# A change to a kernel

A Trainium2 kernel in Tile. Each change is traced through the code before it is run; then its result is given, and at the end why.

## The inputs

The reference program's inputs, by name, type and shape:

~~~text
x: float32 [2, 2048, 512]
ctx_1024: float32 [2, 77, 512]
mask_BxS2_ff1: float32 [2, 77]
g_xattn: float32 [2]
g_ffn: float32 [2]
L0_xattn_Wq: float32 [512, 512]
L0_xattn_bq: float32 [512]
L0_xattn_Wk: float32 [512, 512]
L0_xattn_bk: float32 [512]
L0_xattn_Wv: float32 [512, 512]
L0_xattn_bv: float32 [512]
L0_xattn_Wo: float32 [512, 512]
L0_xattn_bo: float32 [512]
L0_ffn_rhs: float32 [512, 512]
L1_xattn_Wq: float32 [1024, 512]
L1_xattn_Wk: float32 [1024, 512]
L1_xattn_Wv: float32 [1024, 512]
L1_xattn_Wo: float32 [512, 1024]
L1_xattn_bo: float32 [512]
L1_ffn_prototypes: float32 [32, 512]
L1_ffn_B: float32 [32, 16, 512]
L1_ffn_A: float32 [32, 512, 16]
L1_ffn_bias: float32 [32, 512]
L1_ffn_temp: float32 []
~~~

## The kernel

This version passes the check below. Parts that the changes do not touch are left out, as marked.

~~~python
import math
from contextlib import ExitStack
import numpy as np
import concourse.bacc as bacc
import concourse.bass as bass
import concourse.tile as tile
from concourse import bass_isa, bass_utils, mybir
from concourse._compat import with_exitstack
F16 = mybir.dt.float16
F32 = mybir.dt.float32
I32 = mybir.dt.int32
AF = mybir.ActivationFunctionType
ALU = mybir.AluOpType
AX = mybir.AxisListType
PSUM = bass.MemoryType.PSUM
DRAM = bass.MemoryType.DRAM
P = 128
D = 512
NB = 2
T = 2048
S = 77
H = 16
FL = H * S
NBLK = 10
FLP = NBLK * P
LO = FLP - P
MID = LO + FLP - FL
NT = NB * T // P
TPB = T // P
NE = 32
EPS = 1e-5
MAGIC = 12582912.0
LN15 = 15.0 * math.log(2.0)
BIG = 32768.0
G1 = [(0, 6), (6, 12), (12, 16)]
def blk_heads(b):
    lo = b * P
    hi = min(lo + P, FL) - 1
    return lo // S, hi // S + 1
def blk_rows(b):
    return min(P, FL - b * P)
class Unit:
    def __init__(self, base, begin=()):
        self.base, self.begin = base, tuple(begin)
class Life:
    def __init__(self, n, unit):
        self.n, self.unit, self.ops = n, unit, []
class Virt:
    def __init__(self, life, v, chain=()):
        self.life, self.v, self.chain = life, v, chain
    def real(self):
        x = self.life.unit.base
        for f, a, k in self.chain:
            x = getattr(x, f)(*a, **k)
        return x
    def _do(self, f, *a, **k):
        return Virt(self.life, getattr(self.v, f)(*a, **k), self.chain + ((f, a, k),))
    def __getitem__(self, i):
        return self._do("__getitem__", i)
    def rearrange(self, *a, **k):
        return self._do("rearrange", *a, **k)
    def unsqueeze(self, *a):
        return self._do("unsqueeze", *a)
    def broadcast_to(self, *a):
        return self._do("broadcast_to", *a)
    def bitcast(self, *a):
        return self._do("bitcast", *a)
    def __getattr__(self, n):
        return getattr(self.v, n)
def real(v):
    return v.real() if isinstance(v, Virt) else v
class Clock:
    HOP = 0.0
    hot = False
    slack, infl = 0.0, 1.0
    SAME = {"PE": 0.0, "DVE": 0.127, "ACT": 0.143, "POOL": 0.096, "DMA": 0.0}
    OTHER = {"PE": 0.2, "DVE": 0.15, "ACT": 0.15, "POOL": 0.09, "DMA": 0.0}
    def __init__(self):
        self.free = {e: [[0.0, 1e9]] for e in ("PE", "DVE", "ACT", "POOL", "PORT")}
        self.acc, self.end, self.prog, self.warm, self.floor, self.dmas = {}, 0.0, [], 3.4, 0.0, []
        self.ops, self.last, self.log = [], [], []
        self.all, self.units, self.needs = [], {}, {}
    def life(self, cls, unit):
        f = Life(len(self.all), unit)
        f.cls = cls
        self.all.append(f)
        return Virt(f, unit.base)
    def touched(self, ap):
        n, lo, hi, p0, p1 = self.span(ap)
        return [a[6] for q in self.acc.get(n, ()) for a in q if lo < a[1] and hi > a[0]]
    @staticmethod
    def span(ap):
        d = list(ap.ap)
        size = 2 if ap.dtype == F16 else 4
        off, p0, p1 = ap.offset, 0, 1
        if ap.space != DRAM:
            row, n = d.pop(0)
            p0, off = divmod(off, row)
            p1 = p0 + n
        return ap.tensor.name, off * size, (off + sum((n - 1) * s for s, n in d) + 1) * size, p0, p1
    def busy(self, t):
        return max([a[4] for q in self.acc.get(t.tensor.name, ()) for a in q], default=0.0)
    def when(self, ap):
        n, lo, hi, p0, p1 = self.span(ap)
        return max([a[4] for q in self.acc.get(n, ()) for a in q if lo < a[1] and hi > a[0]], default=0.0)
    def ready(self, me, rd, wr, deps=None, acc=None):
        t, acc = self.floor, self.acc if acc is None else acc
        for sp, w in [(s, False) for s in rd] + [(s, True) for s in wr]:
            n, slo, shi, sp0, sp1 = sp
            qs = acc.get(n, ())
            for q in qs if w else qs[:1]:
                for lo, hi, p0, p1, e, g, i in q:
                    if lo < shi and hi > slo and p0 < sp1 and p1 > sp0:
                        hop = self.SAME[g] if g == me else self.OTHER[g] + self.HOP
                        if e + hop > t:
# ... lines 116 to 119 left out
    def spans(self, me, reads, writes):
        rd, wr = [self.span(v) for v in reads], [self.span(v) for v in writes]
        return rd, [(wr[0][0], 0, 2048, 0, P)] if me == "PE" else wr
    @staticmethod
    def own(views, spans):
        return [(f"~{v.life.n}", *s[1:]) if isinstance(v, Virt) else s for v, s in zip(views, spans)]
    def probe(self, stages, reads, writes):
        eng, cost, port = stages[0]
        t = self.ready(eng, *self.spans(eng, reads, writes))
        return self.fit(self.free, eng, t, cost, port)[1] + cost
    def queue(self, t, issue, move):
        q = self.dmas
        i = len(q)
        while i and q[i - 1][0] >= t:
            i -= 1
        while True:
            h = max(t, q[i - 1][0] + q[i - 1][1] if i else 0.0)
            d = max(h + issue[1] + issue[2], q[i - 1][3] if i else 0.0)
            if i == len(q) or (h + issue[1] <= q[i][0] and d + move[1] <= q[i][2]):
                break
            i += 1
# ... lines 141 to 143 left out
    def seek(gaps, t, cost):
        i = len(gaps) - 1
        while i and gaps[i - 1][1] >= t + cost:
            i -= 1
        while max(gaps[i][0], t) + cost > gaps[i][1]:
            i += 1
        return i, max(gaps[i][0], t)
    def fit(self, free, me, t, cost, port):
        while True:
            i, f = self.seek(free[me], t, cost)
            if not port:
                return [(me, i)], f
            j, g = self.seek(free["PORT"], f, cost)
            if g <= f:
                return [(me, i), ("PORT", j)], f
            t = g
    @staticmethod
    def take(gaps, i, first, cost):
        s, e = gaps[i]
        gaps[i : i + 1] = [g for g in ([s, first], [first + cost, e]) if g[1] - g[0] > 0.03]
    def place(self, order, edges, back):
        n = len(self.ops)
        start, end, eng = [0.0] * n, [0.0] * n, [""] * n
        free, self.dmas, warm, sel = {e: [[0.0, 1e9]] for e in ("PE", "DVE", "ACT", "POOL", "PORT")}, [], 3.4, self.sel
        same, other = self.SAME, {e: v + self.HOP for e, v in self.OTHER.items()}
        for i in order:
            alts = self.ops[i][0]
            st = alts[0][0]
            pre = edges[i]
            if len(st) > 1:
                t = 0.0
                for j in pre:
                    g = eng[j]
                    e = end[j] + other[g] if not back else end[j] + other["DMA"]
                    if e > t:
                        t = e
                if back:
                    (a, ca, ga), (b, cb, gb) = st
                    start[i], end[i] = self.queue(t + gb, (b, cb, ga), (a, ca, 0.0))
                else:
                    start[i], end[i] = self.queue(t, *st)
                eng[i] = "DMA"
                continue
            best = None
            for k, (st, late, _) in enumerate(alts):
                me, cost, port = st[0]
                t = 0.0
                for j in pre:
                    g = eng[j]
                    e = end[j] + (same[me] if g == me else other[me] if back else other[g])
                    if e > t:
                        t = e
                gaps = free[me]
                if me == "PE" and not back:
                    if t > gaps[-1][0] + 2.0:
                        warm = t + 3.4
                    if max(gaps[-1][0], t) < warm and not self.hot:
                        cost *= 2
                q, f = self.fit(free, me, t, cost, port)
                v = f + cost + late * cost
                if best is None or v < best[0]:
                    best = (v, k, me, q, f, cost)
            _, sel[i], me, q, f, cost = best
            for g, k in q:
                self.take(free[g], k, f, cost)
            start[i], end[i], eng[i] = f, f + cost, me
        return start, end
    def chains(self, start, end):
        more, by = {}, {}
        for f in self.all:
            by.setdefault(id(f.unit), []).append((min(start[i] for i in f.ops), f.n, f))
        for us in self.units.values():
            for u in us:
                q = sorted(by.get(id(u), ()))
                if q:
                    for i in u.begin:
                        for j in q[0][2].first:
                            more.setdefault(j, set()).add(i)
                for (_, _, f), (_, _, g) in zip(q, q[1:]):
                    for i in f.final:
                        for j in g.first:
                            more.setdefault(j, set()).add(i)
        return more
    def share(self, start, end):
        for c, us in self.units.items():
            at = {id(u): max([end[i] for i in u.begin], default=0.0) for u in us}
            fs = sorted(((min(start[i] for i in f.ops), f.n, f) for f in self.all if f.cls == c))
            for t, _, f in fs:
                u = min(us, key=lambda u: at[id(u)])
                if at[id(u)] > t:
                    return False
                f.unit = u
                at[id(u)] = max(end[i] for i in f.ops)
        return True
    def refine(self, rounds):
        n = len(self.ops)
        self.sel = [0] * n
        base = [set(d) for _, d in self.ops]
        for f in self.all:
            mine = set(f.ops)
            f.first = [i for i in f.ops if not base[i] & mine]
            into = {j for i in f.ops for j in base[i]}
            f.final = [i for i in f.ops if i not in into]
        last = self.last
        start = [q[0] for q in self.prog]
        best = (1e9,)
        for r in range(rounds):
            old = [f.unit for f in self.all]
            if r and not self.share(start, last):
                for f, u in zip(self.all, old):
                    f.unit = u
            more = self.chains(start, last)
            pred = [list(d | more.get(i, set())) for i, d in enumerate(base)]
            succ = [[] for _ in range(n)]
            for i, d in enumerate(pred):
                for j in d:
                    succ[j].append(i)
            order = sorted(range(n), key=lambda i: (-last[i], -i))
            _, me = self.place(order, succ, True)
            order = sorted(range(n), key=lambda i: (-me[i], i))
            start, last = self.place(order, pred, False)
            best = min(best, (max(last), len(self.log), start, list(self.sel), [f.unit for f in self.all]))
            self.log.append(max(last))
        for f, u in zip(self.all, best[4]):
            f.unit = u
        return best[0], best[2], best[3]
    def add(self, fn, stages, reads, writes, order, alts=None):
        alts = [([(e, c * (1.0 if e == "PE" else self.infl), g) for e, c, g in s], late, f)
                for s, late, f in alts or [(stages, 0.0, fn)]]
        stages = alts[0][0]
        me = stages[-1][0]
# ... lines 275 to 278 left out
        self.ready(me, vr, vw, deps, self.needs)
        if len(stages) > 1:
            first, t = self.queue(t, *stages)
        else:
            eng, cost, port = stages[0]
            gaps = self.free[eng]
            if eng == "PE":
                s = gaps[-1][0]
                if t > s + 2.0:
                    self.warm = t + 3.4
                if max(s, t) < self.warm and not self.hot:
                    cost *= 2
            at, first = self.fit(self.free, eng, t, cost, port)
            for g, k in at:
                self.take(self.free[g], k, first, cost)
                if len(self.free[g]) > 80:
                    del self.free[g][0]
            t = first + cost
        i = len(self.prog)
        for f in {v.life for v in reads + writes if isinstance(v, Virt)}:
            f.ops.append(i)
        for acc, ss in ((self.acc, (rd, wr)), (self.needs, (vr, vw))):
            for sp, w in [(s, False) for s in ss[0]] + [(s, True) for s in ss[1]]:
                q = acc.setdefault(sp[0], ([], []))
                if w:
                    for k in range(2):
                        q[k][:] = [a for a in q[k] if not (sp[1] <= a[0] and a[1] <= sp[2] and sp[3] <= a[2] and a[3] <= sp[4])]
                q[0 if w else 1].append((*sp[1:], t, me, i))
        self.ops.append((alts, deps))
        self.last.append(t)
        self.end = max(self.end, t)
        self.prog.append((first, len(self.prog), fn, order, stages[0][:2]))
def _cols(ap):
    n = 1
    for s in ap.shape[1:]:
        n *= s
    return n
class Engine:
    def __init__(self, e, name, clock):
        self.e, self.name, self.clock = e, name, clock
    def __getattr__(self, op):
        f = getattr(self.e, op)
        def call(*a, **k):
            outs, ins = self.parts(a, k)
            self.clock.add(lambda: f(*map(real, a), **{n: real(v) for n, v in k.items()}), self.stages(op, outs, ins, ALU.pow in a), ins, outs, self.name)
        return call
    @staticmethod
    def parts(a, k):
        aps = [v for v in a if hasattr(v, "tensor")]
        kws = {n: v for n, v in k.items() if hasattr(v, "tensor")}
        outs = [kws.pop(n) for n in ("out", "accum_out") if n in kws]
        if "out" not in k and aps:
            outs.insert(0, aps.pop(0))
        return outs, aps + list(kws.values())
    def stages(self, op, outs, ins, power=False):
        o = outs[0]
        n = _cols(o)
        if "dma" in op:
            tr = "transpose" in op
            b = n * o.shape[0] * (2 if o.dtype == F16 else 4)
            run = min(list(v.ap)[-1][1] * (2 if v.dtype == F16 else 4) for v in (o, ins[0]))
            return [("HWDGE", 0.62 if tr else 0.45, 0.65),
                    ("DMA", 0.875e-3 * n if tr else b / (300e3 if run >= 512 else 150e3),
                     (1.4 if tr else 1.7) + self.clock.slack)]
        nm = self.name
        if nm == "PE":
            f32 = ins[0].dtype == F32
            return [(nm, max((4 if f32 else 1) * n * 0.4167e-3 + 0.0037, 1.75e-3 * _cols(ins[0]) if f32 else 0.027), 0.0)]
        ni = max([n] + [_cols(v) for v in ins])
        ptr = sum(1 for v in ins[1:] if _cols(v) == 1)
        ps = any(v.space == PSUM for v in ins)
        if nm == "ACT":
            return [(nm, 0.095 + ni * 0.833e-3 + 0.093 * (ptr + (len(outs) > 1)) - 0.045 * ps, 0.0)]
        inner = [v for v in ins if v.space != PSUM and _cols(v) > 1]
        if nm == "DVE":
            c, two = 1.04e-3, o.space != PSUM and not ps and n > 1
            fast = op in ("tensor_copy", "tensor_scalar")
            if fast and two:
                c = 0.52e-3
            if op == "memset":
                c = 0.52e-3 if o.dtype == F16 else 1.04e-3
            if op == "reciprocal":
                c = 6.25e-3
            port = (fast and two) or (op in ("tensor_tensor", "scalar_tensor_tensor") and len(inner) > 1)
            return [(nm, 0.08 + ni * c + 0.06 * ptr + 0.05 * ps, float(port))]
        if op == "partition_all_reduce":
            return [(nm, 0.6 + ni * 6.3e-3, 1.0)]
        bc = any(s == 0 for v in ins for s, _ in list(v.ap)[1:])
        c = (1.66e-3 if bc else 1.9e-3 if o.dtype == F16 else 2.08e-3) if op == "tensor_tensor" else (0.82e-3 if o.dtype == F16 else 0.86e-3) if op == "memset" else 0.9e-3
        b = 0.46 + 0.17 * n if power else 0.26
        return [(nm, b + ni * c, float(op != "memset"))]
def first_of(choices, *a):
    alts = []
    for e, op, late in choices:
        outs, ins = e.parts(a, {})
        st = e.stages(op, outs, ins)
        alts.append((st, late, lambda f=getattr(e.e, op): f(*map(real, a))))
    c = e.clock
    best = min(range(len(alts)), key=lambda i: c.probe(alts[i][0], ins, outs) + alts[i][1] * alts[i][0][0][1])
    st, late, fn = alts.pop(best)
    alts.insert(0, (st, late, fn))
    c.add(fn, st, ins, outs, choices[best][0].name, alts)
@with_exitstack
def flamingo(ctx: ExitStack, tc: tile.TileContext, I, out):
    nc = tc.nc
    opt = dict(first=(11, 10, 3, 4, 3),carve=('uuuu', 'utt'),bufs=(11, 11, 4, 5, 4, 2),pol=(9, 0, 0.2, 0, -0.5),pr=(10, 0, 5, 5, 0, 0, 0, 0),keep=5,bias=(1,0.6,1),win=-1,bonus=(0, 0, 0, -2),load='wk0 wv0 wk1_0 wq0 wk1_1 wo0 rhs wv1_1 wq1_1 wq1_0 wv1_0 wo1_0 wo1_1 At Bt',l1=1,res=(0, 1),ref=8,lat=(.05,.1,1),whole=(6,1,1,0,0))
    opt.update(I.get("_opt", {}))
    ck = Clock()
    ck.hot = opt.get("hot", False)
    ck.HOP, ck.slack, ck.infl = opt.get("lat", (0.18, 0.0, 1.0))
    V, SC, G, PE, SY = (Engine(e, n, ck) for e, n in (
        (nc.vector, "DVE"), (nc.scalar, "ACT"), (nc.gpsimd, "POOL"), (nc.tensor, "PE"), (nc.sync, "SP")))
    bias_ = opt.get("bias", (0.0, 0.0, 0.0))
    def tt(*a):
        first_of(((V, "tensor_tensor", bias_[0]), (G, "tensor_tensor", 0.0)), *a)
    def cpy(*a):
        first_of(((V, "tensor_copy", bias_[1]), (SC, "copy", 0.0)), *a)
    def zero(t):
        first_of(((V, "memset", bias_[2]), (G, "memset", 0.0)), t, 0.0)
    cp = ctx.enter_context(tc.tile_pool(name="cp", bufs=1))
    pp = ctx.enter_context(tc.tile_pool(name="pp", bufs=1))
    dr = ctx.enter_context(tc.tile_pool(name="dr", bufs=1, space=DRAM))
    psp = ctx.enter_context(tc.tile_pool(name="psp", bufs=1, space=PSUM))
    banks = [psp.tile([P, 512], F32, tag=f"bank{i}", name=f"bank{i}") for i in range(8)]
    dvb = banks.pop()
    banks = [Unit(b) for b in banks]
    ck.units["bank"] = list(banks)
    def ct(name, shape, dt=F32):
        return cp.tile(shape, dt, tag=name, name=name)
    def mm(but=None):
        t = min((b for b in banks if but is None or b is not but.life.unit), key=lambda b: ck.busy(b.base))
        banks.remove(t)
        banks.append(t)
        return ck.life("bank", t)
    slots, LIVES = {}, ("u", "E", "pp", "pt")
    gone = []
    def slot_pool(tag, shape, dt, n):
        slots[tag] = {"free": [], "shape": shape, "dt": dt, "left": n, "n": 0}
    def acq(tag, keep=0):
        r = slots[tag]
        while r["left"] + len(r["free"]) <= keep:
            yield False
        if r["left"]:
            r["left"] -= 1
            r["n"] += 1
            t = cp.tile(r["shape"], r["dt"], tag=f"{tag}_{r['n']}", name=f"{tag}_{r['n']}")
# ... lines 425 to 427 left out
        elif tag in LIVES:
            t = min(r["free"], key=lambda u: ck.when(u.base))
            r["free"].remove(t)
        else:
            t = min(r["free"], key=ck.when)
            r["free"] = [q for q in r["free"] if q is not t]
            return t
        return ck.life(tag, t)
    def add(tag, t, begin=()):
        n_ = len(ck.prog)
        if tag == "pp":
            V.memset(t[:, FL:], 0.0)
        u = Unit(t, list(begin) + list(range(n_, len(ck.prog))))
        ck.units.setdefault(tag, []).append(u)
        return u
    def rel(tag, t):
        slots[tag]["free"].append(t.life.unit if tag in LIVES else t)
    def carve(t, tags):
        flat = t.rearrange("p a n -> p (a n)")
        o = 0
        for g in tags:
            g = {"u": "u", "E": "E", "p": "pp", "t": "pt"}[g]
            n = {"u": D, "E": FL, "pp": FLP // 2, "pt": FLP // 2}[g]
            v = flat[:, o : o + n]
            o += n
            begin = ck.touched(v)
            if g == "pp":
                v = f16v(v)
            elif g == "pt":
                v = f16v(v).rearrange("p (a n) -> p a n", n=P)
            slots[g]["free"].append(add(g, v, begin))
    def until(*names):
        while not all(sw.get(n) for n in names):
            yield False
    def f16v(t):
        return t.bitcast(F16)
    nx, nu, ne, npp, npt, nw = opt.get("bufs", (10, 17, 4, 4, 6, 4))
    n1 = opt.get("first", (10, 8, 4, 2, 2))
    for tag, shape, dt, n in (("x", [P, D], F32, n1[0]), ("u", [P, D], F32, n1[1]), ("E", [P, FL], F32, n1[2]),
                              ("pp", [P, FLP], F16, n1[3]), ("pt", [P, NBLK, P], F16, n1[4]),
                              ("W", [P, 4, D], F32, nw)):
        slot_pool(tag, shape, dt, n)
    def split(h, l, src, scale):
        SC.activation(h, src, AF.Copy, scale=scale)
        V.scalar_tensor_tensor(l, src, scale, h, ALU.mult, ALU.subtract)
    sw = {"l1": 0}
    done = {"x": 0, "L0": 0, "L1": 0}
    mhalf = ct("mhalf", [P, 2])
    V.memset(mhalf, -0.5)
    phalf = ct("phalf", [P, 2])
    V.memset(phalf, 0.5)
    magic = ct("magic", [P, 1])
    V.memset(magic, MAGIC)
    unmagic = ct("unmagic", [P, 1])
    V.memset(unmagic, -MAGIC)
    mx = ct("mx", [P, 18 + P])
    cb = ct("cb", [8, P])
    V.memset(mx, 0.0)
    ipad = pp.tile([P, 320], F16, tag="ipad", name="ipad")
    V.memset(ipad, 0.0)
    G.affine_select(out=ipad[:, 96:224], in_=ipad[:, 96:224], compare_op=ALU.not_equal, fill=1.0,
                    base=0, pattern=[[-1, P]], channel_multiplier=1)
    eye = pp.tile([P, P], F32, tag="eye", name="eye")
    V.tensor_copy(eye, ipad[:, 96:224])
    ctxT = pp.tile([P, 4, NB, S], F32, tag="ctxT", name="ctxT")
    SY.dma_start(out=ctxT, in_=I["ctxT"].rearrange("(k p) b s -> p k b s", p=P))
    cols = ct("cols", [P, 16])
    SY.dma_start(out=cols, in_=I["cols"])
    bq, bk, bv, bo1 = (cols[:, i : i + 4] for i in range(0, 16, 4))
    row = pp.tile([P, D + NB * S + 5], F32, tag="row", name="row")
    mk = row[:, D : D + NB * S].rearrange("p (b s) -> p b s", b=NB)
    gv = row[:, D + NB * S : D + NB * S + 4]
    tmpb = row[:, D + NB * S + 4 :]
    def absmax(c0, src):
        n = len(src.shape) - 1
        V.tensor_reduce(mx[: src.shape[0], c0 : c0 + 1], src, (AX.X, AX.XY, AX.XYZ)[n - 1],
                        ALU.max, apply_absolute_value=True)
    def norm2(c0, src, junk=None):
        n = _cols(src)
        j = None
        if junk is None:
            j = yield from acq("E")
            junk = f16v(j)
        jv = junk[: src.shape[0], :n]
        if len(src.shape) == 3:
            jv = jv.rearrange("p (a b) -> p a b", a=src.shape[1])
        c = mx[: src.shape[0], c0 : c0 + 1]
        SC.activation(jv, src, AF.Square, accum_out=c)
        G.tensor_tensor(c, c, phalf[: src.shape[0], :1], ALU.pow)
        if j is not None:
            rel("E", j)
        yield True
    def gmax(name, c0, c1):
        k = c1 - c0
        am = ct(name, [P, k])
        ps = mm()
        PE.transpose(ps[:, :P], mx[:, c0 : c0 + P], eye)
        V.tensor_reduce(cb[:k, :1], ps[:k, :P], AX.X, ALU.max)
        V.tensor_copy(cb[:k, 1:], cb[:k, :1].broadcast_to([k, P - 1]))
        ps = mm()
        PE.transpose(ps[:, :k], cb[:k, :], eye[:k, :k])
        V.tensor_scalar(am, ps[:, :k], 1e-15, None, ALU.max)
        return am
    def pow2_of(name, am):
        k = am.shape[-1]
        e = ct(name + "_e", [P, k])
        V.tensor_scalar(e.bitcast(I32), am.bitcast(I32), 0x7F800000, None, ALU.bitwise_and)
        s = ct(name + "_s", [P, k])
        V.reciprocal(s, e)
        V.tensor_scalar(s, s, 8192.0, None, ALU.mult)
        return s
    def bound(name, am, add=None):
        t = ct(name, [P, 1])
        V.tensor_tensor(t, am[:, 1:2], am[:, 2:3], ALU.max)
        V.tensor_scalar(t, t, am[:, 0:1], 64.0, ALU.mult, ALU.mult)
        if add is not None:
            V.tensor_tensor(t, t, add, ALU.add)
        V.tensor_scalar(t, t, 1e-15, None, ALU.max)
        return pow2_of(name + "2", t)
    W = {}
    A = ct("A", [P, 4, 2, FL], F16)
    U = ct("U", [P, NBLK, 2, D], F16)
    BB = ct("BB", [P, 4, 2, D], F16)
    AA = ct("AA", [P, 4, 2, D], F16)
    Bh, Bl, Ah, Al = BB[:, :, 0], BB[:, :, 1], AA[:, :, 0], AA[:, :, 1]
    def w32(t):
        return t.bitcast(F32).rearrange("p (k n) -> p k n", k=4)
    uf = U.rearrange("p k a n -> p (k a n)")
    for n, ts in (("Wb", [BB.rearrange("p k a n -> p (k a n)")]), ("Wa", [AA.rearrange("p k a n -> p (k a n)")]),
                  ("Wu", [uf[:, i * 4096 : (i + 1) * 4096] for i in range(2)])):
        slots[n] = {"free": [w32(t) for t in ts], "left": 0}
    wtag = {}
    def loader():
        src = {"wk0": I["wk0T"], "wq0": I["wq0T"], "wv0": I["wv0T"], "wo0": I["wo0T"], "rhs": I["rhs"],
               "wk1_0": I["wk1T"][:, :512], "wk1_1": I["wk1T"][:, 512:],
               "wq1_0": I["wq1"][:512, :], "wq1_1": I["wq1"][512:, :],
               "wv1_0": I["wv1T"][:, :512], "wv1_1": I["wv1T"][:, 512:],
               "wo1_0": I["wo1T"][:512, :], "wo1_1": I["wo1T"][512:, :],
               "Bt": I["Bt"], "At": I["At"]}
        names = opt.get("load", "wk0 wq0 wv0 wo0 rhs wk1_0 wk1_1 wq1_0 wq1_1 wv1_0 wv1_1 wo1_0 wo1_1 Bt At").split()
        for i, n in enumerate(names):
            if all(q in ("wo1_0", "wo1_1", "Bt", "At") for q in names[i:]):
                sw["late"] = True
            tags = {"Bt": ("Wb",), "At": ("Wa",), "wo1_0": ("W",), "wo1_1": ("W",),
                    **opt.get("wtags", {"wq1_0": ("Wu", "W"), "wq1_1": ("Wu", "W")})}.get(n, ("Wb", "Wa", "W", "Wu"))
            def at(k):
                q = slots[k]
                return 0.0 if q["left"] else min([ck.when(t) for t in q["free"]], default=1e9)
            while min(map(at, tags)) == 1e9:
                yield False
            k = min(tags, key=at)
            t = yield from acq(k)
            wtag[n] = k
            if i == 2:
                sw["rowd"] = True
                SY.dma_start(out=row, in_=I["row"].unsqueeze(0).broadcast_to([P, D + NB * S + 5]))
            SY.dma_start(out=t, in_=src[n].rearrange("(k p) n -> p k n", p=P))
            W[n] = t
            ck.end = 0.0
            yield True
        sw["loaded"] = True
    def early_over():
        while not sw.get("late") or len(slots["Wu"]["free"]) < 2:
            yield False
    def wget(n):
        while n not in W:
            yield False
        return W[n]
    def wrel(n):
        rel(wtag[n], W.pop(n))
    def proj(wt, evac):
        for m2 in range(2):
            ps = mm()
            for m in range(2):
                mo = 2 * m2 + m
                o = ps[:, m * NB * S : (m + 1) * NB * S]
                for k in range(4):
                    PE.matmul(o, wt[:, k, mo * P : (mo + 1) * P], ctxT[:, k].rearrange("p b s -> p (b s)"),
                              start=(k == 0), stop=(k == 3))
            evac(m2, ps)
            yield True
    def evac_bias(dst, bias):
        def f(m2, ps):
            for m in range(2):
                mo = 2 * m2 + m
                SC.activation(dst[:, mo, :], ps[:, m * NB * S : (m + 1) * NB * S], AF.Identity,
                              bias=bias[:, mo : mo + 1])
        return f
    kst = ct("kst", [P, H, S], F16)
    v0 = ct("v0", [P, 2, NBLK, 96], F16)
    wq0h = ct("wq0h", [P, 4, D], F16)
    wq0l = ct("wq0l", [P, 4, D], F16)
    wo0h = ct("wo0h", [P, 4, D], F16)
    wo0l = ct("wo0l", [P, 4, D], F16)
    c0 = ct("c0", [P, 1])
    c1 = ct("c1", [P, 1])
    kf = pp.tile([P, 4, NB * S], F32, tag="kf", name="kf")
    vf = pp.tile([P, 4, NB * S], F32, tag="vf", name="vf")
    kst1_d = dr.tile([P, H, S], F16, tag="kst_d", name="kst_d")
    kb_d = dr.tile([2, H, S], F16, tag="kb_d", name="kb_d")
    v01_d = dr.tile([P, 2 * NBLK * 96], F16, tag="v0_d", name="v0_d")
    A1_d = dr.tile([P, 8, FL], F16, tag="A_d", name="A_d")
    U1_d = dr.tile([4, 2, P, FLP], F16, tag="U_d", name="U_d")
    S_ = {}
# ... lines 632 to 637 left out
    def build_k(b, dst):
# ... lines 639 to 642 left out
        cpy(m, mk[96:, b, :].unsqueeze(1).broadcast_to([32, H, S]))
        for i, a in enumerate((0, 1, 0)):
            for j in range(4):
                d = dst[32 * i : 32 * i + 32].rearrange("p (g j) s -> p g j s", j=4)
# ... lines 647 to 650 left out
        bl = f16v(t)[:4, 8 * S + FL : 16 * S + FL].rearrange("p (a g s) -> p a g s", a=2, g=4)
        for g2, ps in enumerate(ps2):
            for g in range(2):
                PE.matmul(ps[:4, g * S : (g + 1) * S], bsel[:, 2 * g2 + g, :], kf[:, 2 * g2 + g, b * S : (b + 1) * S],
                          start=True, stop=True)
            gs = slice(2 * g2, 2 * g2 + 2)
# ... lines 657 to 666 left out
    def prepK():
        w = yield from wget("wk0")
        yield from proj(w, evac_bias(kf, bk))
        wrel("wk0")
        absmax(0, kf)
        yield True
        S_["K"] = pow2_of("sK", gmax("amK", 0, 1))
        yield from until("row")
        V.tensor_scalar(sKb, anyv, S_["K"], None, ALU.mult)
        sw["kf"] = True
        yield from build_k(0, kst)
        sw["k"] = True
# ... lines 679 to 697 left out
    def prepQ():
        w = yield from wget("wq0")
        yield from norm2(1, w, wq0h.rearrange("p k n -> p (k n)"))
        absmax(17, bq)
# ... lines 702 to 706 left out
        V.tensor_scalar(c0, c0, 2.0 ** 32, None, ALU.mult)
        V.tensor_tensor(sWq, sWq, c0, ALU.min)
        V.tensor_tensor(c0, sWq, S_["K"], ALU.mult)
        V.tensor_scalar(sBb, anyv, c0, 1.0 / (512.0 * BIG), ALU.mult, ALU.mult)
# ... lines 711 to 714 left out
        yield True
        wrel("wq0")
        sw["q"] = True
    def build_v(b, v0):
        for hl in range(2):
# ... lines 720 to 728 left out
                    V.scalar_tensor_tensor(vbd[r, :, c], src, S_["V"][r, :], vbd[r, :, c],
                                           ALU.mult, ALU.subtract)
            yield True
            for half in range(2):
                ps = mm()
                for q in range(5):
                    k = half * 5 + q
                    h0, h1 = blk_heads(k)
                    o = ps[:, q * 96 : q * 96 + 96]
                    gs = sorted({h // 4 for h in range(h0, h1)})
                    for i, g in enumerate(gs):
                        w0 = 128 + 128 * k - 308 * g
                        st = 96 - 32 * (4 * g - h0)
                        PE.matmul(o, vbd[:, g, w0 : w0 + 128], ipad[:, st : st + 96],
                                  start=(i == 0), stop=(i == len(gs) - 1))
                cpy(v0[:, hl, half * 5 : half * 5 + 5, :],
                        ps[:, :480].rearrange("p (q n) -> p q n", n=96))
# ... lines 746 to 768 left out
    def prep0b():
        yield from build_k(1, kst1_d)
        vs = yield from acq("E")
        v01 = f16v(vs)[:, : 2 * NBLK * 96].rearrange("p (a k n) -> p a k n", a=2, k=NBLK)
        yield from build_v(1, v01)
        SY.dma_start(out=v01_d, in_=f16v(vs)[:, : 2 * NBLK * 96])
        rel("E", vs)
        sw["0b"] = True
        yield True
# ... lines 778 to 812 left out
    def compact(name):
        return pp.tile([P, NB, 8, S], F32, tag=name, name=name)
    def evac_heads(kc, i):
        def f(m2, ps):
            mo = 4 * i + 2 * m2
            cpy(kc[:, :, mo : mo + 2, :], ps[:, : 4 * S].rearrange("p (m b s) -> p b m s", m=2, b=2))
        return f
    def fold(wof, kc, b, prs, ms):
        a = mm()
        ps2 = a, mm(a)
        o = 0
        for m in ms:
            for pr in prs:
                for r in range(2):
                    rs = slice(64 * r, 64 * r + 64)
                    PE.matmul(ps2[r][:, o : o + S], wof(pr)[rs, m * P : (m + 1) * P], kc[rs, b, pr, :],
                              start=True, stop=True)
                o += S
        return [ps[:, :o] for ps in ps2]
    def head2(t, pr0, n, r):
        return t[:, 2 * pr0 * S : 2 * (pr0 + n) * S].rearrange("p (m r s) -> p m r s", m=n, r=2)[:, :, r, :]
# ... lines 834 to 912 left out
        for src, kc, sc, bias in ((I["wq1"], S_["k1"], S_["A"], None), (I["wo1T"], S_["v1"], S_["U"], bo1)):
# ... lines 914 to 957 left out
    def prepM():
# ... lines 959 to 965 left out
        ones = pp.tile([P, P], F32, tag="ones", name="ones")
# ... lines 967 to 1019 left out
    def sml(c, lo, hi):
        n = x_t[c].tensor.name
        if n not in small:
            small[n] = cp.tile([P, 128], F32, tag=f"s_{n}", name=f"s_{n}")
        return small[n][:, lo:hi]
    where_ = {}
    def pst(c, lo, hi):
        n = x_t[c].tensor.name
        i = where_.setdefault(n, len(where_))
        assert i < 12
        return dvb[:, 17 * i + lo : 17 * i + hi]
# ... lines 1031 to 1033 left out
        st = sml(c, 0, 6)
# ... lines 1035 to 1082 left out
    def softmax(E3, o, h0, h1, raw, nm, su, scale, shift):
        o3 = o.rearrange("p (h s) -> p h s", s=S)
        V.tensor_reduce(raw[:, h0:h1], o3, AX.X, ALU.max, negate=True)
        V.tensor_scalar(nm[:, h0:h1], raw[:, h0:h1], scale, shift, ALU.mult, ALU.add)
        for h in range(h0, h1):
            SC.activation(E3[:, h, :], o3[:, h - h0, :], AF.Exp, bias=nm[:, h : h + 1],
                          scale=scale, accum_out=su[:, h : h + 1])
    def mm12(ps, xv, wh, wl, stop=True):
        n = 0
        for x0, w_ in ((0, wh), (0, wl), (4, wh)):
            for k in range(4):
                PE.matmul(ps, xv[:, x0 + k, :], w_(k), start=(n == 0), stop=stop and n == 11)
                n += 1
    def L0(c):
# ... lines 1097 to 1132 left out
        E = yield from acq("E", 0 if sw.get("U") else opt.get("res", (0, 0))[0])
# ... lines 1134 to 1176 left out
        V.tensor_reduce(am, xn, AX.X, ALU.max, apply_absolute_value=True)
# ... lines 1178 to 1181 left out
        SC.activation(xn, xn, AF.Identity, bias=magic, scale=iv)
# ... lines 1183 to 1185 left out
        SC.activation(h, xn, AF.Identity, bias=unmagic)
# ... lines 1187 to 1202 left out
    def L1(c):
# ... lines 1204 to 1220 left out
        E = yield from acq("E", 0 if sw.get("U") else opt.get("res", (0, 0))[0])
# ... lines 1222 to 1239 left out
        held = banks.pop()
# ... lines 1241 to 1253 left out
    def M1(c):
# ... lines 1255 to 1269 left out
        V.scalar_tensor_tensor(n0, o, c5, np2, ALU.mult, ALU.add)
        V.tensor_scalar(nd, n0, xq, 0.0, ALU.subtract, ALU.min)
        m8 = sml(c, 16, 24)
        V.max(m8, nd)
# ... lines 1274 to 1294 left out
        ps = mm()
        mm12(ps, xv, lambda k: Bh[:, k, :], lambda k: Bl[:, k, :])
        rel("u", xT)
        SC.activation(wt[:, 0:NE], w, AF.Copy, scale=2.0 ** 14)
# ... lines 1299 to 1306 left out
        ps = mm()
        mm12(ps, hv, lambda k: Ah[:, k, :], lambda k: Al[:, k, :], stop=False)
        PE.matmul(ps, wT[:96, :], bst, start=False, stop=True)
        rel("u", hT)
        wts.append((wt, top, wT, pw))
        V.scalar_tensor_tensor(xt, ps, c6, xt, ALU.mult, ALU.add)
        b, r = divmod(c, TPB)
# ... lines 1314 to 1316 left out
    def chain(c):
        while done["x"] != c:
            yield False
        xt = yield from acq("x")
        done["x"] += 1
        b, r = divmod(c, TPB)
        SY.dma_start(out=xt, in_=I["x"][b, r * P : (r + 1) * P, :])
        x_t[c] = xt
        yield True
        for i, f in enumerate((L0, F0, L1, M1)):
            ph[c] = i
            yield from f(c)
    def grow(dst):
        for i, t_ in enumerate(("x", "u", "E", "pp", "pt")):
            slots[t_]["left"] += dst[i] - size[i]
            size[i] = dst[i]
    def more():
        yield from until("loaded")
        cv = opt.get("carve", ("uuuu", "uuuu", "ppt", "ttt"))
        for i in range(nw):
            t = yield from acq("W")
            carve(t, cv[i])
        yield from until("M", "A", "U")
        carve(S_["k1"][:, 0], opt.get("c1", "u"))
        carve(S_["v1"][:, 0], opt.get("c2", "u"))
        grow(opt.get("mid", size))
        yield from until("1b")
        carve(S_["k1"][:, 1], opt.get("c1", "u"))
        carve(S_["v1"][:, 1], opt.get("c2", "u"))
        gone.extend((ipad, eye, ctxT, row, kf, vf))
        grow((nx, nu, ne, npp, npt))
    def second():
        yield from until("M")
        yield from prep0b()
        yield from prep1b()
    size = list(n1)
    def where(g):
        o = []
        while g is not None:
            o.append(f"{g.__name__}:{g.gi_frame.f_lineno}")
            g = g.gi_yieldfrom
        return o
    nch = opt.get("nch") or NT
    stg, late, age, urge, end = opt.get("pol", (9.0, 0.0, 0.5, 0.0, 0.0))
    pr = opt.get("pr", (0,) * 9)
    jobs = [[0.0, -urge - u_, g, 0] for u_, g in zip((0,) + tuple(pr), (
        loader(), prepK(), prepQ(), prepB(), prepV(), prepR(), prepA(), prepU(), prepM()))]
    jobs += [[0.0, -99.0, more(), 0], [0.0, late, second(), 0]]
    jobs += [[stg * c, c, chain(c), 0] for c in range(nch)]
    bonus = opt.get("bonus", (0.0, 0.0, 0.0, 0.0))
    blocked, now, marks, fin = [], 0.0, {}, {}
    steps, win = {}, opt.get("win", 1.0)
    def step(j):
        return (j[2].__name__, j[3])
    def est(j):
        t = j[0] + (j[1] if j[2].__name__ != "chain" else 0.0)
        eng, cost = steps.get(step(j), ("", 0.0))
        for s, e in ck.free.get(eng, ()):
            if max(s, t) + cost <= e:
                return max(s, t)
        return t
    def key(j):
        if j[2].__name__ != "chain":
            return j[0] + j[1]
        return j[0] - bonus[ph.get(j[1], 0)] + (age if len(jobs) + len(blocked) > nx else end) * j[1]
    tab = opt.get("tab")
    span_ = {}
    def ident(j):
        return (j[2].__name__, j[1] if j[2].__name__ == "chain" else 0, j[3])
    def pick():
        if tab:
            return min((tab.get(ident(j), j[0]), i) for i, j in enumerate(jobs))[1]
        if win < 0:
            return min((key(j), i) for i, j in enumerate(jobs))[1]
        es = [(est(j), j) for j in jobs]
        t0 = min(e for e, _ in es)
        def prio(e, j):
            if j[2].__name__ != "chain":
                return (-1000.0, e)
            a_ = age if len(jobs) + len(blocked) > nx else end
            return (a_ * j[1] - bonus[ph.get(j[1], 0)], e)
        return min(((prio(e, j), i) for i, (e, j) in enumerate(es) if e <= t0 + win))[1]
    while jobs or blocked:
        if not jobs:
            print({t: (q["left"], len(q["free"])) for t, q in slots.items()}, [(b[1], where(b[2])) for b in blocked])
        assert jobs, "no job can go on"
        j = jobs[pick()]
        if j[0] > opt.get("stop", 1e9):
            print("work", sum(q[4][1] for q in ck.prog if q[4][0] == "PE" and q[0] < opt["stop"] - 50.0))
            raise SystemExit
        n_ = len(ck.prog)
        ck.end = 0.0
        ck.floor = 0.0 if tab else j[0] if j[2].__name__ == "second" or (j[2].__name__ == "chain" and j[1] not in x_t) else 0.0
        try:
            ok = next(j[2])
        except StopIteration:
            ok = None
        if ok is False:
            jobs.remove(j)
            blocked.append(j)
            continue
        now = max(now, j[0])
        for n in sw:
            marks.setdefault(n, now)
        if ok is None and j[2].__name__ == "chain":
            fin[j[1]] = now
        if ok is None:
            jobs.remove(j)
        else:
            if len(ck.prog) > n_:
                steps.setdefault(step(j), ck.prog[n_][4])
                span_[ident(j)] = (n_, len(ck.prog))
            j[0] = max(j[0], ck.end)
            j[3] += 1
        for b in blocked:
            b[0] = max(b[0], now)
        jobs += blocked
        blocked = []
    if opt.get("vt"):
        print("marks", {n: round(t, 1) for n, t in marks.items()}, {c: round(t) for c, t in fin.items()})
        print("virtual", {n: round(q[-1][0], 1) for n, q in ck.free.items()})
        if opt["vt"] == 2:
            raise SystemExit
    if opt.get("man", 1):
        ctx.enter_context(tc.manual_schedule())
    prog = [(p[0], i, p[2]) for i, p in enumerate(ck.prog)]
    if opt.get("ref"):
        end_, st, sel = ck.refine(opt["ref"])
        ck.rst = st
        prog = [(st[i], i, ck.ops[i][0][sel[i]][2]) for i in range(len(st))]
        if opt.get("get") is not None:
            opt["get"]["end"] = end_
            opt["get"]["st"] = st
            opt["get"]["tab"] = {k: min(st[a:b]) for k, (a, b) in span_.items()}
            opt["get"]["span"] = span_
        if opt.get("vt") == 3:
            raise SystemExit
    for t, _, fn in sorted(prog, key=lambda q: q[:2]):
        r = fn()
        if opt.get("log") is not None:
            opt["log"][r.ins.name] = t
def build(shapes, nch=None, opt=None):
    nc = bacc.Bacc("TRN2", target_bir_lowering=False, num_devices=1)
    I = {n: nc.dram_tensor(n + "_dram", list(s), F32, kind="ExternalInput").ap() for n, s in shapes.items()}
    I["_opt"] = dict(opt or {}, nch=nch)
    out = nc.dram_tensor("out_0_dram", [NB, T, D], F32, kind="ExternalOutput").ap()
    with tile.TileContext(nc, auto_bufs=True, schedule_with_timeline_sim=True) as tc:
        flamingo(tc, I, out)
    nc.finalize()
    return nc
def lay(a):
    f = {k: np.asarray(v) for k, v in a.items()}
    c = np.ascontiguousarray
    return {
        "x": f["x"],
        "cols": c(np.concatenate([f[n].reshape(4, P).T for n in (
            "L0_xattn_bq", "L0_xattn_bk", "L0_xattn_bv", "L1_xattn_bo")], 1)),
        "row": np.concatenate([f["L0_xattn_bo"], f["mask_BxS2_ff1"].reshape(-1), f["g_xattn"], f["g_ffn"],
                               f["L1_ffn_temp"].reshape(1)]),
        "ctxT": c(f["ctx_1024"].transpose(2, 0, 1)),
        "wq0T": c(f["L0_xattn_Wq"].T),
        "wk0T": c(f["L0_xattn_Wk"].T),
        "wv0T": c(f["L0_xattn_Wv"].T),
        "wo0T": c(f["L0_xattn_Wo"].T),
        "rhs": f["L0_ffn_rhs"],
        "wq1": f["L1_xattn_Wq"],
        "wk1T": c(f["L1_xattn_Wk"].T),
        "wv1T": c(f["L1_xattn_Wv"].T),
        "wo1T": c(f["L1_xattn_Wo"].T),
        "protoT": c(f["L1_ffn_prototypes"].T),
        "Bt": c(f["L1_ffn_B"].transpose(2, 0, 1).reshape(D, D)),
        "At": c(f["L1_ffn_A"].transpose(0, 2, 1).reshape(D, D)),
        "mbias": f["L1_ffn_bias"],
    }
def kernel(**inputs):
    a = lay(inputs)
    nc = build({k: v.shape for k, v in a.items()})
    r = bass_utils.run_bass_kernel_spmd(nc, [{k + "_dram": v for k, v in a.items()}], core_ids=[0])
    return r.results[0]["out_0_dram"]
~~~

## The check

Each version is built for the chip and then run in the instruction-level simulator with its race detector on. The run must end, and the outputs must be finite and agree with the reference within bounds. A version can fail by a data race, a semaphore race, a deadlock, NaN or inf, wrong values, a read of memory that it has not written, or a refusal by the build. The simulator fills memory that was never written with NaN and refuses most reads of bytes that still belong to an earlier tile. Tile gives a tile its slot at its first write; tiles of one tag take their slots in the order in which the code first writes them, while other ready work may be reordered; a deadlock over slots is found when the kernel is built. The race detector takes semaphore waits and drains, with what follows from them, as order. Queue order serves between TensorE's matmuls and transposes, except in the row-tile case below; on another engine it does not order a compute instruction's write after an earlier compute instruction's read, whatever the distance. It also counts as data races, when nothing orders them, two engines on one PSUM bank and 32-partition quadrant, reads included; two matmuls from different row tiles of one tiling mode into one bank and quadrant; and two Pool instructions in which different Q7 cores both read or both write the same 16 partitions, the cores being counted from each operand's start partition. A wait on an engine's compute instruction covers its earlier compute instructions. Most reads of SBUF or PSUM bytes last written under another tensor's name are refused, padding included.

## Change 1, to the kernel above

~~~diff
--- before.py
+++ after.py
@@ -208,6 +208,29 @@
                 self.take(free[g], k, f, cost)
             start[i], end[i], eng[i] = f, f + cost, me
         return start, end
+    BEAT = 0.2165
+    def lulls(self, st, upto, head):
+        sel = [self.ops[i][0][self.sel[i]][0] for i in range(len(st))]
+        pe = sorted((st[i], st[i] + g[0][1]) for i, g in enumerate(sel) if g[0][0] == "PE")
+        held = {}
+        for f in self.all:
+            if f.cls == "bank":
+                held.setdefault(id(f.unit), []).append((min(st[i] for i in f.ops), max(st[i] + sel[i][0][1] for i in f.ops)))
+        e = 1.5
+        for n, (s, t) in enumerate(pe):
+            if e > upto:
+                break
+            gap = s - e + (head if n == 0 else 0.0)
+            if gap > 0.25:
+                best = None
+                for u in self.units["bank"]:
+                    q = held.get(id(u), ())
+                    if not any(a < s and b + 0.3 > e for a, b in q):
+                        since = max([b for _, b in q if b <= e], default=0.0)
+                        best = min(best or (since, u), (since, u), key=lambda v: v[0])
+                if best:
+                    yield e, max(1, int((gap - 0.05) / self.BEAT)), best[1].base
+            e = max(e, t)
     def chains(self, start, end):
         more, by = {}, {}
         for f in self.all:
@@ -381,10 +404,10 @@
 @with_exitstack
 def flamingo(ctx: ExitStack, tc: tile.TileContext, I, out):
     nc = tc.nc
-    opt = dict(first=(11, 10, 3, 4, 3),carve=('uuuu', 'utt'),bufs=(11, 11, 4, 5, 4, 2),pol=(9, 0, 0.2, 0, -0.5),pr=(10, 0, 5, 5, 0, 0, 0, 0),keep=5,bias=(1,0.6,1),win=-1,bonus=(0, 0, 0, -2),load='wk0 wv0 wk1_0 wq0 wk1_1 wo0 rhs wv1_1 wq1_1 wq1_0 wv1_0 wo1_0 wo1_1 At Bt',l1=1,res=(0, 1),ref=8,lat=(.05,.1,1),whole=(6,1,1,0,0))
+    opt = dict(first=(11, 10, 3, 4, 3),carve=('uuuu', 'utt'),bufs=(11, 11, 4, 5, 4, 2),pol=(9, 0, 0.2, 0, -0.5),pr=(10, 0, 5, 5, 0, 0, 0, 0),keep=5,bias=(1,0.6,1),win=-1,bonus=(0, 0, 0, -2),load='wk0 wv0 wk1_0 wq0 wk1_1 wo0 rhs wv1_1 wq1_1 wq1_0 wv1_0 wo1_0 wo1_1 At Bt',l1=1,res=(0, 1),ref=8,heat=270.0,lat=(.05,.1,1),whole=(6,1,1,0,0))
     opt.update(I.get("_opt", {}))
     ck = Clock()
-    ck.hot = opt.get("hot", False)
+    ck.hot = opt.get("heat", 0.0) > 0.0
     ck.HOP, ck.slack, ck.infl = opt.get("lat", (0.18, 0.0, 1.0))
     V, SC, G, PE, SY = (Engine(e, n, ck) for e, n in (
         (nc.vector, "DVE"), (nc.scalar, "ACT"), (nc.gpsimd, "POOL"), (nc.tensor, "PE"), (nc.sync, "SP")))
@@ -487,6 +510,8 @@
     V.memset(ipad, 0.0)
     G.affine_select(out=ipad[:, 96:224], in_=ipad[:, 96:224], compare_op=ALU.not_equal, fill=1.0,
                     base=0, pattern=[[-1, P]], channel_multiplier=1)
+    heat = pp.tile([P, 512], F16, tag="heat", name="heat")
+    V.memset(heat, 1.0)
     eye = pp.tile([P, P], F32, tag="eye", name="eye")
     V.tensor_copy(eye, ipad[:, 96:224])
     ctxT = pp.tile([P, 4, NB, S], F32, tag="ctxT", name="ctxT")
@@ -569,7 +594,7 @@
             if all(q in ("wo1_0", "wo1_1", "Bt", "At") for q in names[i:]):
                 sw["late"] = True
             tags = {"Bt": ("Wb",), "At": ("Wa",), "wo1_0": ("W",), "wo1_1": ("W",),
-                    **opt.get("wtags", {"wq1_0": ("Wu", "W"), "wq1_1": ("Wu", "W")})}.get(n, ("Wb", "Wa", "W", "Wu"))
+                    "wq1_0": ("Wu", "W"), "wq1_1": ("Wu", "W")}.get(n, ("Wb", "Wa", "W", "Wu"))
             def at(k):
                 q = slots[k]
                 return 0.0 if q["left"] else min([ck.when(t) for t in q["free"]], default=1e9)
@@ -1451,6 +1476,9 @@
             opt["get"]["span"] = span_
         if opt.get("vt") == 3:
             raise SystemExit
+        for t, k, b in ck.lulls(st, opt.get("heat", 0.0), opt.get("head", 3.0)):
+            for j in range(k):
+                prog.append((t + j * ck.BEAT, -1, lambda b=b: nc.tensor.matmul(b, heat[:, :P], heat, start=True, stop=True)))
     for t, _, fn in sorted(prog, key=lambda q: q[:2]):
         r = fn()
         if opt.get("log") is not None:
~~~

### Trace

1. The hunks, in order.
   - `BEAT` and `lulls`: walks the refined PE intervals up to `upto`, and yields a start time, a count and a bank base for each gap.
   - `opt` gains `heat=270.0`. `ck.hot` becomes `opt.get("heat", 0.0) > 0.0`, which is True and removes the cold doubling of PE cost.
   - A new tile `heat`, [128, 512] F16, tag `heat`, pool `pp`, is written by `V.memset(heat, 1.0)`.
   - `tags` in `loader` replaces `opt.get("wtags", {...})` by its own default.
   - After `refine`, matmuls from `heat` into the yielded bank are appended to `prog` with times `t + j * ck.BEAT` and index -1. The sorted loop then emits them.

2. Loader hunk. `wtags` is absent from the printed `opt`, so the literal is the value already in use. Nothing changes.

3. Operands and space. `heat[:, :P]` is a [128, 128] stationary operand and `heat` a [128, 512] moving operand, both F16. The output `b` is [128, 512] F32. That is one 2 KiB bank, which the Trainium skill gives as the limit for one matmul. The tile costs 1 KiB per partition. The full SBUF total cannot be formed from the printed lines, and the growth is small. Each product is a sum of 128 ones, so every element written is 128.0, and F16 and F32 both hold the values exactly.

4. Can `ck.hot` break a dependency? It only changes modelled durations. `ready`, `refine` and `chains` still take order from spans and lives, and `place` respects `pred`. Different start times are possible, but no lost edge appears in the printed part. Parts of `ready` and `add` are left out.

5. Does `lulls` use matching data? `st` comes from the best round, while `self.sel` is the last round's choice. PE operations have a single alternative, so the PE intervals are right. A bank life that ends in `cpy` may take its end cost from the wrong engine, so `b` can be off by a fraction of a microsecond. The test `b + 0.3 > e` and the emission by start time keep that last reader ahead of a filler: its start lies before `b`. This closes as harmless to order.

6. Later gaps, `n > 0`. For a gap of 1.0: int(0.95 / 0.2165) = 4 fillers, at e, e+0.2165, e+0.433 and e+0.6495, all before `s`. For a gap of 0.26: int(0.21 / 0.2165) = 0, raised to 1, at e. A chosen bank has no life with `a < s and b + 0.3 > e`, so each life is over before e or begins at or after `s`. The fillers fall between lives in code order. Tile then orders each write after the previous readers and before the next writers. These gaps close by that condition.

7. Do the fillers leave stale `has_written` bits that matter? A filler has `start=True`, which clears and sets the bank's bits. A following life whose first matmul has `start=(k == 0)` overwrites. In `mm12`, `start=(n == 0)` does the same. Between lives this is sound.

8. The first gap, `n == 0`. The line is `gap = s - e + (head if n == 0 else 0.0)` with `e = 1.5` and head 3.0. The bank test still uses `a < s`, with no head. The count is int((s - 1.5 + 3.0 - 0.05) / 0.2165). Taking s = 7.0 as an example gives int(8.45 / 0.2165) = 39 fillers. The first is at 1.5, the middle one (j = 19) at 5.61, and the last (j = 38) at 9.727. Filler j = 26 is at 7.129, already past s, so j = 26 to 38 are 13 fillers after the first real PE instruction. For any s above 1.5 the tail reaches roughly s + 2.5 to s + 2.75.

9. Which bank receives them? No life starts before the first PE instruction unless another engine writes the bank first, so every bank has `since` 0.0. `min` with `key=v[0]` keeps the first of equals, so `best[1]` is `units["bank"][0]`, bank0.

10. Who else uses bank0 then? In `share` all `at` values begin at 0.0, lives are sorted by first start, and `u = min(us, ...)` gives the first life the first unit: bank0. Its start is `a = s`, which `a < s` does not exclude. Should the best round be round 0, or every `share` up to it fail, the units stay as `mm()` gave them: the first call finds every bank at 0.0 and also takes bank0. That early life could start somewhat after s, but an early one within the tail is likely.

11. Following one such life, the K projection: `PE.matmul(o, wt[...], ctxT[...], start=(k == 0), stop=(k == 3))`. Each costs max(4 × 154 × 0.4167e-3 + 0.0037, 0.224) = 0.26, so the eight matmuls take about 2.1 in model time. With a filler every 0.2165, at least one falls between k = 0 and k = 1. It covers all 512 columns, clears and sets the bits, and leaves 128.0. On a chip the k = 1 matmul then has no start flag and adds to 128.0; the k = 0 partial sum is gone. If the first life is instead a set of transposes, a filler between a transpose and its evacuation puts 128.0 into what is read.

12. Could sorting or Tile move the tail back before s? `sorted(prog, key=lambda q: q[:2])` emits by time, and index -1 only wins ties. Dependencies follow the emitted order: filler after the k = 0 write, k = 1 after the filler. PE matmuls complete in program order, so there is no race. On a chip the evacuation would get proper waits and read finite wrong data.

13. New name `heat`: is it written before its first read in emission order? The fillers never go through `ck.add`, so the memset has no successor in the model. `place` therefore gives it low priority. It costs 0.08 + 512 × 0.52e-3 = 0.346. Printed DVE memsets ahead of it are four small ones (0.326), `mx` (0.232) and `ipad` (0.246). `eye` adds 0.147, and up to five `pp` pads add 0.105 each, for about 1.475 against the first filler at 1.5. More initial memsets may stand in the omitted prep code. If its start passes 1.5, the first filler reads unwritten `heat`. The printed lines cannot settle this; it stays a possible earlier stop.

14. NaN or inf: 128.0 is finite, scales are taken from absolute maxima or from `norm2`, and `softmax` subtracts the row maximum. Offsets should stay finite.

15. Ranking. The head fillers run past s into the bank that the first life owns, and this follows from the printed arithmetic whatever s is. The unwritten `heat` read would come earlier but depends on unseen lines. The forecast is a run that ends with finite but wrong values.

Verdict before the run: it gives wrong values (chance of passing: 8 in 100).

### Result

The version read memory that it had not written, or went out of bounds.

~~~text
RuntimeError: Attempt to read data for sbuf tensor heat_81 (id: 13) accessed memory that's uninitialized
~~~

## Trying a fix

Step 13 found it: heat_81 is read by a filler near 1.5, before `V.memset(heat, 1.0)`, placed without successors, is emitted. The repair must emit that write before every filler. Steps 8 to 11 also need the head fillers kept before the first real PE instruction.

~~~diff
--- before.py
+++ after.py
@@ -217,5 +217,5 @@
             if f.cls == "bank":
                 held.setdefault(id(f.unit), []).append((min(st[i] for i in f.ops), max(st[i] + sel[i][0][1] for i in f.ops)))
-        e = 1.5
+        e = min(1.5, pe[0][0])
         for n, (s, t) in enumerate(pe):
             if e > upto:
@@ -230,5 +230,6 @@
                         best = min(best or (since, u), (since, u), key=lambda v: v[0])
                 if best:
-                    yield e, max(1, int((gap - 0.05) / self.BEAT)), best[1].base
+                    k = max(1, int((gap - 0.05) / self.BEAT))
+                    yield e, k, min(self.BEAT, (s - e) / k), best[1].base
             e = max(e, t)
     def chains(self, start, end):
@@ -512,5 +513,4 @@
                     base=0, pattern=[[-1, P]], channel_multiplier=1)
     heat = pp.tile([P, 512], F16, tag="heat", name="heat")
-    V.memset(heat, 1.0)
     eye = pp.tile([P, P], F32, tag="eye", name="eye")
     V.tensor_copy(eye, ipad[:, 96:224])
@@ -1477,7 +1477,8 @@
         if opt.get("vt") == 3:
             raise SystemExit
-        for t, k, b in ck.lulls(st, opt.get("heat", 0.0), opt.get("head", 3.0)):
+        prog.append((-1.0, -1, lambda: nc.vector.memset(heat, 1.0)))
+        for t, k, d, b in ck.lulls(st, opt.get("heat", 0.0), opt.get("head", 3.0)):
             for j in range(k):
-                prog.append((t + j * ck.BEAT, -1, lambda b=b: nc.tensor.matmul(b, heat[:, :P], heat, start=True, stop=True)))
+                prog.append((t + j * d, -1, lambda b=b: nc.tensor.matmul(b, heat[:, :P], heat, start=True, stop=True)))
     for t, _, fn in sorted(prog, key=lambda q: q[:2]):
         r = fn()
~~~

Time -1.0 puts the memset before every filler, and Tile orders the reads after it. The spacing keeps the same filler count, but every head filler is now emitted before s, so no partial sum in bank0 is overwritten. No tile is added. The remaining risks are bank use outside the recorded lives in left-out lines, or reuse of `pp` memory around `gone` while fillers still read `heat`. Both seem less likely than a pass. Chance of passing: 80 in 100.

The patched version passed the check.

The pass confirms that writing `heat` first removes the reported read. That the head fillers would have broken values is not proven, since no run tested that hunk alone; the patched version was not run on a chip. The patch cures the fault without extra order. It gives up the head fillers' `BEAT` spacing and their tail past s, while the printed formula still sets their count. The risk named around `gone` was a guess at left-out lines.

## Why change 1 failed

Tile derives waits from emitted order, and the loop over `sorted(prog, key=lambda q: q[:2])` sets that order. A recorded write whose readers bypass `ck.add` has no modelled successor to hold it early. Before the change every printed call through `Engine` was recorded together with its operands.

The second fault, by the code, has this rule: a matmul with `start=True` must not fall inside another accumulation group in the same bank and quadrant; a filler writes all four quadrants. The bank test ended at s, but the head tail did not.

On a chip this read alone would likely do no harm (not run). No consumer wants a filler's product, and the Trainium skill's PSUM page says a matmul with `first_mm` overwrites data, so later groups discard it. The misplaced head fillers are another matter.

The trace in hindsight. Step 13 reached the cause and left it "a possible earlier stop"; step 15 then ranked it below the bank fault. Step 13 summed only the operations it could list, and said itself that more might stand in the omitted code. Its sum, about 1.476 on a recount, left only some 0.024 before 1.5. The printed `order = sorted(range(n), key=lambda i: (-me[i], i))` favours DVE operations with long chains of successors over this one, so that margin deserved no trust. An unwritten read also stops the run, and this one would come earlier, which favoured it as the forecast once both faults were in view.

The numbers in step 8 recount correctly: 39 fillers, the last at 9.727, 13 of them past s = 7.0. The overwritten partial sums of steps 10 to 12 are a sound second fault by the code, though no run showed it alone. The patched version lacks it, because `min(self.BEAT, (s - e) / k)` keeps the head fillers ahead of the first real PE instruction. Step 5 rightly found the stale `self.sel` harmless to order, and the patched version passes with it unchanged.

To carry over. When instructions are added outside a kernel's own scheduling model, check that the writer of their operand is tied to them in emitted order. A recorded write whose readers the model cannot see may be emitted after them, wherever its call stands in the source.
